# A change to a kernel

A Trainium2 kernel in raw Bass. Each change is traced through the code before it is run; then its result is given, and at the end why.

## The inputs

The reference program's inputs, by name, type and shape:

~~~text
dense_ctx: float32 [1024, 16]
ids: int32 [1024, 32]
tbl_0: float32 [1000, 16]
tbl_1: float32 [1250, 16]
tbl_2: float32 [1000, 16]
tbl_3: float32 [125000, 16]
tbl_4: float32 [1250, 16]
tbl_5: float32 [125000, 16]
tbl_6: float32 [1000, 16]
tbl_7: float32 [1250, 16]
tbl_8: float32 [1250, 16]
tbl_9: float32 [125000, 16]
tbl_10: float32 [12500, 16]
tbl_11: float32 [12500, 16]
tbl_12: float32 [125000, 16]
tbl_13: float32 [1250, 16]
tbl_14: float32 [125000, 16]
tbl_15: float32 [125000, 16]
tbl_16: float32 [12500, 16]
tbl_17: float32 [1250, 16]
tbl_18: float32 [1000, 16]
tbl_19: float32 [12500, 16]
tbl_20: float32 [12500, 16]
tbl_21: float32 [1250, 16]
tbl_22: float32 [1000, 16]
tbl_23: float32 [1250, 16]
tbl_24: float32 [1000, 16]
tbl_25: float32 [1250, 16]
tbl_26: float32 [1000, 16]
tbl_27: float32 [1250, 16]
tbl_28: float32 [12500, 16]
tbl_29: float32 [1250, 16]
tbl_30: float32 [1000, 16]
tbl_31: float32 [1250, 16]
W_top1: float32 [208, 512]
b_top1: float32 [512]
W_top2: float32 [512, 256]
b_top2: float32 [256]
W_top3: float32 [256, 1]
L0_rec_W0: float32 [32, 32, 64]
L0_rec_W1: float32 [32, 64, 64]
L0_rec_W2: float32 [32, 64, 64]
~~~

## The kernel

This version passes the check below. Parts that the changes do not touch are left out, as marked.

~~~python
from contextlib import ExitStack
import numpy as np
import concourse.bass as bass
from concourse import mybir
F32 = mybir.dt.float32
I32 = mybir.dt.int32
BF16 = mybir.dt.bfloat16
ALU = mybir.AluOpType
ACT = mybir.ActivationFunctionType
AX_X = mybir.AxisListType.X
B, M, D = 1024, 32, 16
H = 64
P = 128
NT = B // P
SIDES, BLOCKS, ROWS = 2, 2, 32
COLS = ROWS * D
WIDE = BLOCKS * COLS
TILES = M * H // P
TILES0 = 16 * M // P
F1, F2 = 512, 256
NCTX = 16
PARTS = 3
K3 = H + NCTX
A, Bs = 0, 1
QUADS, Q = 4, 32
SLOTS = M // QUADS
TURNS = 2
V, W, X = range(3)
ROTATIONS = np.array([[1, 2, 3, 4], [6, 9, 11, 14], [12, 13, 15, 16]])
GROUPS = 16
PER_GROUP = P // GROUPS
X_ROWS = M + M // 2
PITCH = B * D + 1088
E_SHIFT = (2, 3)
# ... lines 35 to 37 left out
WRAP = SLOTS
PHASES = [(0, 0, A), (0, 1, A), (0, 0, Bs), (0, 2, A), (0, 1, Bs)]
for _i in range(NT):
    PHASES += [(_i, 2, A)] if _i > 0 else []
    PHASES += [(_i + 1, 0, A)] if _i + 1 < NT else []
    PHASES += [(_i, 2, Bs)]
    if _i + 1 < NT:
        PHASES += [(_i + 1, 0, Bs), (_i + 1, 1, A), (_i + 1, 1, Bs)]
NUMBER = {ph: n for n, ph in enumerate(PHASES)}
def pool_share(i, layer, side):
    if layer == 0:
        return 0
    if i == 0:
        return 4 if (layer, side) == (1, A) else 3
    if i == NT - 1 or (i == NT - 2 and layer == 2):
        return 5
    return {(1, A): 4, (1, Bs): 4, (2, A): 3, (2, Bs): 2}[layer, side]
POOL_AT = {0: (), 2: (5, 10), 3: (4, 8, 11), 4: (3, 6, 9, 11), 5: (2, 4, 6, 8, 10)}
LATE_AT = (5, 7, 9, 11)
def tile_of(turn, slot):
    return turn * SLOTS + slot % 2 * (SLOTS // 2) + slot // 2
def steps_of(i, layer, side):
    if layer == 0:
        return [("dve", tile, bank, sb) for tile, bank, sb in (LAYER0_FIRST if (i, side) == (0, A) else LAYER0)]
    share = pool_share(i, layer, side)
    dve = [("dve", tile_of(turn, s), turn, s) for turn in range(TURNS)
           for s in range(SLOTS - share if turn == 0 else SLOTS)]
    pool = [("pool", tile_of(0, s), 0, s) for s in range(SLOTS - share, SLOTS)]
    out = []
    for k, step in enumerate(dve):
        at = POOL_AT[share] if (i, layer) != (0, 1) or side else LATE_AT
        while pool and at[share - len(pool)] == k:
            out.append(pool.pop(0))
        out.append(step)
    return out
STEPS = [steps_of(*ph) for ph in PHASES]
STEP_ENDS = np.cumsum([len(s) for s in STEPS]).tolist()
DVE_STEPS = [(n, k) for n, s in enumerate(STEPS) for k, step in enumerate(s) if step[0] == "dve"]
POOL_STEPS = [(n, k) for n, s in enumerate(STEPS) for k, step in enumerate(s) if step[0] == "pool"]
DVE_COUNT = {nk: c + 1 for c, nk in enumerate(DVE_STEPS)}
POOL_COUNT = {nk: c + 1 for c, nk in enumerate(POOL_STEPS)}
def step_count(n, k):
    return STEP_ENDS[n] - len(STEPS[n]) + k + 1
def last_use(n, bank):
    return max(DVE_COUNT[n, k] for k, step in enumerate(STEPS[n]) if step[0] == "dve" and step[2] == bank)
def slot_users(i, side, slot, who, count):
    return max([count[n, k] for layer in (1, 2) for n in [NUMBER[i, layer, side]]
                for k, step in enumerate(STEPS[n]) if step[0] == who and step[3] == slot], default=0)
RING, POOL_RING, ACCS, OUTS = 6, 4, 3, 2
IN_PHASE = {(0, 1, A): 0, (0, 2, A): 7, (0, 1, Bs): 7, (0, 2, Bs): 8, (1, 1, A): 5, (1, 1, Bs): 5}
EARLY = 20
def later_gathers():
    queue = [(j, m) for j in range(2, NT) for m in range(M)]
    out = {}
    at = 0
    for i, layer, side in PHASES:
        count = {0: 0, 1: (M - EARLY) // 2, 2: EARLY // 2}[layer]
        count = IN_PHASE.get((i, layer, side), 0 if i == 0 else count)
        out[i, layer, side] = queue[at:at + count]
        at += count
    return out
LATER = later_gathers()
SUM_ROWS = [(layer, side) for layer in range(3) for side in range(SIDES)]
LAST_IN3 = Bs * BLOCKS * ROWS
SUMS = {}
for _n, _ph in enumerate(PHASES[:-1]):
    SUMS.setdefault(next(m for m in range(_n + 1, len(PHASES)) if PHASES[m][1]), []).append(_ph)
def sums_after(n, k):
    at = {1: (8,), 2: (7, 9)}[len(SUMS[n])] if n in SUMS else ()
    return [SUMS[n][at.index(k)]] if k in at else []
SUMMED = [ph for n in sorted(SUMS) for ph in SUMS[n]] + [PHASES[-1]]
H1_AT, H2_AT, Y_AT = (1, Bs, 12), (2, A, 6), (2, A, 13)
PICKED = (((0, 2), (6, 24)), ((18, 22, 26, 30),), ((4, 8), (1,)), ((7, 17, 27),), ((13, 21, 29),), ((23, 25), (31,)))
PICKS = [(0, g) for g in range(6)] + [(1, g) for g in range(4)]
LINES, PER_LINE = 125, (8, 10)
MOST = max(PER_LINE)
WHOLE = 1.5 * 2 ** 23
SPREAD_AT = (0, 1, 2, 3, 0, 1, 4, 4, 4, 4)
ACC_AT = (0, 1, 2, 0, 1, 2, 1, 2, 1, 2)
HOTS = 3
PICKED_EVEN = 3
def earlier_user(banks, q):
    return max([k + 1 for k in range(q) if banks[k] == banks[q]], default=0)
ALL_PICKED = sorted(m for group in PICKED for run in group for m in run)
GATHERED = [[m for m in range(M) if m not in [t for j, g in PICKS if j == i for run in PICKED[g] for t in run]]
            for i in range(NT)]
FIRST_GATHERS = [[m for m in GATHERED[0] if m % 2 == odd] for odd in range(2)]
W0_LOADS = 12
LOADED_BY_ACT = (0, 2, 18, 22, 4, 8, 7, 13, 23, 25)
N_TOP_LOADS = 6
TURNED = ((0, 0, A),)
def build(nc, ids, ctx_t, tables, sel, ident, w0a, w0b, w0d, w1, w2, wt1, bt1, wt2, bt2, wt3, out):
    with ExitStack() as stack:
        def sb(name, shape, dt=F32):
            return stack.enter_context(nc.sbuf_tensor(name, shape, dt))
        def sem(name):
            return stack.enter_context(nc.semaphore(name))
        w0_sb = sb("w0_sb", [P, TILES0, H])
        w0d_sb = sb("w0d_sb", [P, H])
        w1_sb = sb("w1_sb", [P, TILES, H])
        w2_sb = sb("w2_sb", [P, TILES, H])
        wt1_sb = sb("wt1_sb", [P, 2, F1])
        wt2_sb = sb("wt2_sb", [P, F1 // P, F2])
        wt3_sb = sb("wt3_sb", [P, F2 // P])
        bt1_sb = sb("bt1_sb", [P, F1 // P])
        bt2_sb = sb("bt2_sb", [P, F2 // P])
        idx = sb("idx", [P, NT, M], I32)
        emb = sb("emb", [P, 2, M, D])
        x0rep = sb("x0rep", [P, X0_GROUPS, SLOTS, WIDE])
        lay = sb("lay", [P, SIDES, len(E_SHIFT), WIDE])
        squares = sb("squares", [P, SIDES, WIDE])
        xk_copy = sb("xk_copy", [P, SIDES, WIDE])
        z = sb("z", [P, RING, WIDE])
        z_pool = sb("z_pool", [P, POOL_RING, WIDE])
        quotient = sb("quotient", [P, len(PER_LINE), M])
        line = sb("line", [P, 2, len(PER_LINE), M], BF16)
        rest = sb("rest", [P, 2, len(PER_LINE), M])
        count_p = sb("count_p", [P, 1])
        count_j = sb("count_j", [P, MOST])
        ident_f = sb("ident_f", [P, P])
        ident_b = sb("ident_b", [P, P], BF16)
        mask = sb("mask", [P, 2, 4 * MOST])
        select = sb("select", [M // 2, P])
        from_row = sb("from_row", [M // 2, P])
        layer_out = sb("layer_out", [P, OUTS, COLS])
        row_sums = sb("row_sums", [P, 2, len(SUM_ROWS), ROWS])
        in12 = sb("in12", [P, P])
# ... lines 165 to 171 left out
        lines = flat[0:LINES, 0:lines_end].rearrange("p (t c) -> p t c", c=MOST * D)
        hots_end = lines_end + HOTS * COLS
        hots = flat[0:LINES, lines_end:hots_end].rearrange("p (k c) -> p k c", c=COLS)
        chosen = flat[:, hots_end:hots_end + 2 * COLS].rearrange("p (k c) -> p k c", c=COLS)
        def per_line(m):
            return tables[m].shape[0] // LINES
        def of_group(g):
            group = [m for run in PICKED[g] for m in run]
            n = per_line(group[0])
            return group, len(group), n, PER_LINE.index(n)
        w0a_sb, w0b_sb = [z[:, n, 0:TILES0 * H].rearrange("p (t k) -> p t k", t=TILES0) for n in range(2)]
        xk = stack.enter_context(nc.psum_tensor("xk", [P, TURNS, WIDE], F32))
        acc = stack.enter_context(nc.psum_tensor("acc", [P, ACCS, COLS], F32))
        top = stack.enter_context(nc.psum_tensor("top", [P, COLS], F32))
        def spread_bank(q):
            k = SPREAD_AT[q]
            return xk[:, k // 2, k % 2 * COLS:(k % 2 + 1) * COLS] if k < 4 else top
        w0ab_in = sem("w0ab_in")
        w0_summed = sem("w0_summed")
# ... lines 191 to 193 left out
        w0_in = sem("w0_in")
        w1_in = sem("w1_in")
        w2_in = sem("w2_in")
        top_in = sem("top_in")
# ... lines 198 to 225 left out
        xk_ready = [sem(f"xk_ready{turn}") for turn in range(TURNS)]
        half_filled = sem("half_filled")
        z_ready = sem("z_ready")
        z_pool_ready = sem("z_pool_ready")
        step_done = sem("step_done")
        acc_taken = sem("acc_taken")
        reduced = sem("reduced")
        cleared = sem("cleared")
# ... lines 234 to 250 left out
        x0_rows = nc.dram_tensor("x0_rows", (X_ROWS, PITCH), F32)
        w0_twice = nc.dram_tensor("w0_twice", (P // M, 2, M * TILES0 * H), F32).ap()
        w1_wrap = nc.dram_tensor("w1_wrap", (P, WRAP, H), F32)
        w2_wrap = nc.dram_tensor("w2_wrap", (P, WRAP, H), F32)
        block = stack.enter_context(nc.Block())
        def lays_before(i, side):
            return sum((j, 0, side) not in TURNED for j in range(i + 1))
        def copied_before(n):
            return sum(PHASES[m][1] < 2 for m in range(n + 1))
        def load_w0(queue, lo, hi):
            here_by = [0 * ROTATIONS[V], 0 * ROTATIONS[W], ROTATIONS[V], 0 * ROTATIONS[X]]
            there_by = [ROTATIONS[V], ROTATIONS[W], ROTATIONS[W], ROTATIONS[X]]
            for t, q in [divmod(n, P // M) for n in range(lo, hi)]:
                shift = int(there_by[t][q] - here_by[t][q])
                r = (shift - 1) // 2
                first = 0 if shift % 2 == 0 else 1
                start = int(first - here_by[t][q]) % M
                rows = w0_twice[q].rearrange("n (r t k) -> (n r) t k", r=M, t=TILES0)[start:start + M, t, :]
                tiles = w0_sb[r::PER_GROUP, 0:TILES0:TILES0 - 1, :] if shift % 2 == 0 else w0_sb[r::PER_GROUP, 1:3, :]
                queue.dma_start(tiles, rows.rearrange("(g e) k -> g e k", e=2)).then_inc(w0_in, 16)
        def make_wrap(queue, wrap, src, done):
            for at, t in ((0, TILES - WRAP // 2), (WRAP // 2, 0)):
                queue.dma_start(bass.AP(wrap, at * H, [[WRAP * H, P], [1, WRAP // 2 * H]]),
                                src[:, t:t + WRAP // 2, :].rearrange("p t k -> p (t k)")).then_inc(done, 16)
        def save_first(queue, odd):
            queue.wait_ge(gathered_first[odd], 16 * len(FIRST_GATHERS[odd]))
            queue.wait_ge(picked_out, PICKED_EVEN if odd == 0 else len(PICKED))
            for lo, hi, row in ((0, M, odd), (0, X_ROWS - M, M + odd)):
                dst = bass.AP(x0_rows, row * PITCH, [[D, P], [2 * PITCH, (hi - lo) // 2], [1, D]])
                queue.dma_start(dst, emb[:, 0, lo + odd:hi:2, :]).then_inc(saved_first[odd], 16)
        def load_lines(queue, by_act, g):
            for m in of_group(g)[0]:
                if (m in LOADED_BY_ACT) == by_act:
                    queue.dma_start(lines[:, ALL_PICKED.index(m), 0:per_line(m) * D],
                                    tables[m].rearrange("(p j) d -> p (j d)", p=LINES)).then_inc(lines_in[g], 16)
        @block.sync
        def _(sp):
# ... lines 288 to 296 left out
            for g in range(2, len(PICKED)):
                load_lines(sp, False, g)
            make_wrap(sp, w1_wrap, w1, w1_wrap_in)
            sp.dma_start(idx[:, 2:NT, :], ids[2 * P:B, :].rearrange("(t p) m -> p t m", p=P)).then_inc(idx_in, 16)
            def save_x0(i, lo, hi, row, done):
                dst = bass.AP(x0_rows, row * PITCH + i * P * D, [[D, P], [PITCH, hi - lo], [1, D]])
                sp.dma_start(dst, emb[:, i % 2, lo:hi, :]).then_inc(done, 16)
            def columns(i, side):
                return (i * SIDES + side) * WIDE
            def load_lay(i, side, n):
                src = bass.AP(x0_rows, E_SHIFT[n] * PITCH + columns(i, side),
                              [[2 * PITCH, GROUPS], [2 * PITCH, PER_GROUP], [1, WIDE]])
                sp.dma_start(lay[:, side, n, :], src).then_inc(lay_in[side][n], 16)
            def load_rows(i, side):
                if i == 0:
                    sp.wait_ge(cleared, 1)
                sp.dma_start(squares[0:M, side, :],
                             bass.AP(x0_rows, columns(i, side), [[PITCH, M], [1, WIDE]])).then_inc(rows_in[side], 16)
            def load_x0(i, side, slot):
                g = (i * SIDES + side) % X0_GROUPS
                src = bass.AP(x0_rows, slot * PITCH + columns(i, side),
                              [[2 * PITCH, GROUPS], [0, PER_GROUP], [1, WIDE]])
                sp.dma_start(x0rep[:, g, slot, :], src).then_inc(x0_in[g][slot], 16)
            def load_side(i, side):
                if i > 0:
                    sp.wait_ge(step_done, STEP_ENDS[NUMBER[i - 1, 0, side]])
                load_rows(i, side)
                load_lay(i, side, 0)
                if i > 0:
                    load_lay(i, side, 1)
                for slot in range(SLOTS):
                    bi, bs = divmod(i * SIDES + side - X0_GROUPS, SIDES)
                    if bi >= 0:
                        sp.wait_ge(z_ready, slot_users(bi, bs, slot, "dve", DVE_COUNT))
                        used = slot_users(bi, bs, slot, "pool", POOL_COUNT)
                        if used:
# ... lines 333 to 376 left out
        def _(pool):
            def gather(i, m, landed):
                pool.indirect_dma_start(
                    out=emb[:, i % 2, m, :], out_offset=None, in_=tables[m],
                    in_offset=bass.IndirectOffsetOnAxis(ap=idx[:, i, m:m + 1], axis=0),
                ).then_inc(landed, 16)
# ... lines 383 to 397 left out
            def gather_later(j, m):
                if m == 0:
                    if j == 2:
                        pool.wait_ge(idx_in, 16)
                        for odd in range(2):
                            pool.wait_ge(saved_first[odd], 32)
                    else:
                        pool.wait_ge(x0_saved[j % 2], 32 * ((j - 1) // 2))
                gather(j, m, gathered[j % 2])
            for n, (i, layer, side) in enumerate(PHASES):
# ... lines 408 to 412 left out
                for c, k in enumerate(mine):
# ... lines 414 to 419 left out
                    pool.wait_ge(x0_in[g % X0_GROUPS][slot], 16 * (g // X0_GROUPS + 1))
                    pool.wait_ge(xk_copied, copied_before(NUMBER[i, layer - 1, side]))
                    count = POOL_COUNT[n, k]
                    if count > POOL_RING:
                        pool.wait_ge(step_done, step_count(*POOL_STEPS[count - 1 - POOL_RING]))
                    pool.tensor_mul(z_pool[:, (count - 1) % POOL_RING, :], x0rep[:, g % X0_GROUPS, slot, :],
                                    xk_copy[:, side, :]).then_inc(z_pool_ready, 1)
        @block.tensor
        def _(pe):
            halves = [slice(n * H, (n + 1) * H) for n in range(2)]
            def keep_busy(count, at):
                for n in range(2 * count):
                    pe.matmul(at[halves[n % 2], :], w1_sb[:, 0, :],
                              w1_sb[:, 0:COLS // H, :].rearrange("p t k -> p (t k)"), start=True, stop=True)
            def columns_of(m, half):
                return slice(m * P + half * H, m * P + (half + 1) * H)
            def make_h1(i):
# ... lines 437 to 440 left out
                for m in range(F1 // P):
# ... lines 442 to 444 left out
                    for half in range(2):
                        last = pe.matmul(top[halves[half], m * P:(m + 1) * P], wt1_sb[0:K3, 1, columns_of(m, half)],
                                         in3[:], start=False, stop=True)
                last.then_inc(unit_ready, 1)
            def make_h2(i):
                pe.wait_ge(unit_taken, 3 * i + 1)
                for m in range(F2 // P):
                    for k in range(F1 // P):
                        for half in range(2):
                            last = pe.matmul(top[halves[half], m * P:(m + 1) * P], wt2_sb[:, k, columns_of(m, half)],
                                             h1[:, k, :], start=(k == 0), stop=(k == F1 // P - 1))
                last.then_inc(unit_ready, 1)
            def make_y(i):
                pe.wait_ge(unit_taken, 3 * i + 2)
                for k in range(F2 // P):
                    for half in range(2):
                        last = pe.matmul(top[halves[half], 0:1], h2[:, k, halves[half]], wt3_sb[:, k:k + 1],
                                         start=(k == 0), stop=(k == F2 // P - 1))
                last.then_inc(unit_ready, 1)
            def make_last():
                h1_bank = [xk[:, m // 2, m % 2 * COLS:m % 2 * COLS + P] for m in range(F1 // P)]
                h2_bank = [acc[:, (len(PHASES) + m) % ACCS, 0:P] for m in range(F2 // P)]
                pe.wait_ge(last_in12, 1)
                for m in range(F1 // P):
                    for half in range(2):
                        pe.matmul(h1_bank[m][halves[half], :], wt1_sb[:, 0, columns_of(m, half)], in12[:],
                                  start=True, stop=False)
                keep_busy(1, top)
# ... lines 473 to 475 left out
                for m in range(F1 // P):
                    for half in range(2):
                        op = pe.matmul(h1_bank[m][halves[half], :], wt1_sb[0:K3, 1, columns_of(m, half)], in3[:],
                                       start=False, stop=True)
                    op.then_inc(last_h1_made, 1)
                pe.wait_ge(acc_taken, len(PHASES) - 1)
                for k in range(F1 // P):
                    if k % 2 == 0:
                        pe.wait_ge(last_h1_act, k // 2 + 1)
                    else:
                        pe.wait_ge(last_h1_dve, k // 2 + 1)
                    for m in range(F2 // P):
                        for half in range(2):
                            op = pe.matmul(h2_bank[m][halves[half], :], wt2_sb[:, k, columns_of(m, half)], h1[:, k, :],
                                           start=(k == 0), stop=(k == F1 // P - 1))
                        if k == F1 // P - 1:
# ... lines 492 to 496 left out
            def spread_lines(q):
                i, g = PICKS[q]
                group, _, _, kind = of_group(g)
                pe.wait_ge(lines_known, i + 1)
                if earlier_user(SPREAD_AT, q):
                    pe.wait_ge(hot, earlier_user(SPREAD_AT, q))
                for t, m in enumerate(group):
                    op = pe.matmul(spread_bank(q)[0:LINES, t * P:(t + 1) * P],
                                   line[:, i, kind, m:m + 1].to_broadcast([P, LINES]), ident_b[:], start=True, stop=True)
                op.then_inc(spread, 1)
            def pick(q):
                _, g = PICKS[q]
                group, _, n, _ = of_group(g)
                pe.wait_ge(lines_in[g], 16 * len(group))
                pe.wait_ge(hot, q + 1)
                if earlier_user(ACC_AT, q):
                    pe.wait_ge(cleared_out, earlier_user(ACC_AT, q))
                for t, m in enumerate(group):
                    op = pe.matmul(acc[:, ACC_AT[q], t * n * D:(t + 1) * n * D], hots[:, q % HOTS, t * P:(t + 1) * P],
                                   lines[:, ALL_PICKED.index(m), 0:n * D], start=True, stop=True)
                op.then_inc(picked, 1)
            def turn_rows(odd):
                pe.wait_ge(gathered_first[odd], 16 * len(FIRST_GATHERS[odd]))
                pe.wait_ge(picked_out, PICKED_EVEN if odd == 0 else len(PICKED))
                if odd:
                    pe.wait_ge(rows_copied, 1)
                else:
                    pe.wait_ge(hot, 4)
                for d in range(D):
                    op = pe.matmul(xk[0:M // 2, 1, d * BLOCKS * ROWS:(d + 1) * BLOCKS * ROWS], emb[:, 0, odd:M:2, d], ident_f[:, 0:BLOCKS * ROWS],
                                   start=True, stop=True)
                op.then_inc(rows_turned, 1)
            def select_rows(layout):
                pe.wait_ge(rows_copied, layout + 1)
                if layout == 0:
                    pe.wait_ge(hot, 6)
                for c in range(BLOCKS):
                    for half in range(2):
                        op = pe.matmul(xk[halves[half], layout, c * COLS:(c + 1) * COLS], select[:, halves[half]],
                                       lay[0:M // 2, A, layout, c * COLS:(c + 1) * COLS], start=True, stop=True)
                op.then_inc(xk_ready[layout], 1)
            pe.wait_ge(constants, 4)
# ... lines 539 to 562 left out
            for n, (i, layer, side) in enumerate(PHASES):
                w = {0: w0_sb, 1: w1_sb, 2: w2_sb}[layer]
                bank = acc[:, n % ACCS, :]
                if (i, layer, side) == (0, 2, A):
                    pe.wait_ge(w2_in, 16 * 12)
                if n >= ACCS:
                    pe.wait_ge(acc_taken, n - ACCS + 1)
                else:
                    pe.wait_ge(cleared_out, max(q + 1 for q in range(len(PICKS)) if ACC_AT[q] == n))
                if n == 1:
                    pe.wait_ge(w1_in, 16 * 12)
                for k, (who, tile, _, _) in enumerate(STEPS[n]):
                    if i > 0 and (layer, side, k) == H1_AT:
                        make_h1(i - 1)
                    if i > 0 and (layer, side, k) == H2_AT:
                        make_h2(i - 1)
                    if i > 0 and (layer, side, k) == Y_AT:
                        make_y(i - 1)
                    if who == "pool":
                        src = z_pool[:, (POOL_COUNT[n, k] - 1) % POOL_RING, :]
                        pe.wait_ge(z_pool_ready, POOL_COUNT[n, k])
                    else:
                        src = z[:, (DVE_COUNT[n, k] - 1) % RING, :]
                        pe.wait_ge(z_ready, DVE_COUNT[n, k])
                    last = k == len(STEPS[n]) - 1
                    if layer == 0 and last:
                        pe.wait_ge(squares_ready, i * SIDES + side + 1)
                        for c in range(BLOCKS):
                            pe.matmul(bank[c * H:(c + 1) * H, :], w0d_sb[:],
                                      squares[:, side, c * COLS:(c + 1) * COLS],
                                      start=False, stop=False)
                    for c in range(BLOCKS):
                        mm = pe.matmul(bank[c * H:(c + 1) * H, :], w[:, tile, :], src[:, c * COLS:(c + 1) * COLS],
                                       start=(k == 0), stop=last)
                    mm.then_inc(step_done, 1)
            make_last()
        @block.scalar
        def _(act):
            def load_w(dst, src, tiles, done, pieces):
                half = SLOTS // 2
                for turn, lo, hi, h, t in pieces:
                    for odd in range(2):
                        at = turn * SLOTS + odd * half
                        rows = bass.AP(src, ((odd * H + h) * tiles + t) * H,
                                       [[(PER_GROUP * tiles + 1) * H, hi - lo], [tiles * H, PER_GROUP], [1, half * H]])
                        act.dma_start(dst[lo * PER_GROUP:hi * PER_GROUP, at:at + half, :].rearrange("p t k -> p (t k)"),
                                      rows).then_inc(done, 16)
            STRAIGHT = ((0, 0, 8, 0, 0), (0, 8, 12, 0, 8), (1, 0, 4, Q, 0), (1, 4, 12, 0, 4))
            WRAPPED = ((0, 12, 16, Q, 0), (1, 12, 16, 0, 0))
            def copy_rows(odd):
                act.wait_ge(rows_turned, odd + 1)
                act.activation(lay[0:M // 2, A, odd, :].rearrange("p (b d) -> p b d", d=D),
                               xk[0:M // 2, 1, :].rearrange("p (d b) -> p b d", d=D), ACT.Copy).then_inc(rows_copied, 1)
            for g in range(len(PICKED)):
                load_lines(act, True, g)
            act.wait_ge(cleared, 1)
            act.dma_start(w0d_sb[0:M, :], w0d).then_inc(w0d_in, 16)
            act.wait_ge(w0_twice_in, 32)
            load_w0(act, 0, 8)
            copy_rows(0)
            load_w0(act, 8, W0_LOADS)
            load_w(w1_sb, w1.tensor, TILES, w1_in, STRAIGHT[:2])
            save_first(act, 1)
            copy_rows(1)
            load_w(w1_sb, w1.tensor, TILES, w1_in, STRAIGHT[2:])
            def square(i, side):
                act.wait_ge(rows_in[side], 16 * (i + 1))
                of_side = squares[0:M, side, :]
                act.activation(of_side, of_side, ACT.Square).then_inc(squares_ready, 1)
            square(0, A)
            act.wait_ge(w1_wrap_in, 32)
            load_w(w1_sb, w1_wrap, WRAP, w1_in, WRAPPED)
            make_wrap(act, w2_wrap, w2, w2_wrap_in)
            def fill_first(n):
                if PHASES[n] in TURNED:
                    return
                i, layer, side = PHASES[n]
                if layer == 0 and n:
                    square(i, side)
                if n:
                    act.wait_ge(z_ready, last_use(n - 1, 0))
                if layer == 0:
                    act.wait_ge(lay_in[side][0], 16 * lays_before(i, side))
                    src = lay[:, side, 0, :]
                else:
                    act.wait_ge(xk_copied, copied_before(NUMBER[i, layer - 1, side]))
                    src = xk_copy[:, side, :]
                act.activation(xk[:, 0, :], src, ACT.Copy).then_inc(xk_ready[0], 1)
            def fill_first_at_once(n):
                i, layer, side = PHASES[n]
                bank = acc[:, (n - 1) % ACCS, :]
                act.wait_ge(step_done, STEP_ENDS[n - 1])
                for half in range(2):
                    op = act.activation(xk[half * H:(half + 1) * H, 0, 0:COLS], bank[0:H, :], ACT.Relu)
                op.then_inc(xk_ready[0], 1)
            def fill_second(n):
                if PHASES[n] in TURNED:
                    return
                i, layer, side = PHASES[n]
                if n:
                    act.wait_ge(z_ready, last_use(n - 1, 1))
                if layer == 0:
                    act.wait_ge(lay_in[side][1], 16 * lays_before(i, side))
                    act.activation(xk[:, 1, :], lay[:, side, 1, :], ACT.Copy).then_inc(xk_ready[1], 1)
                else:
                    act.wait_ge(xk_copied, copied_before(NUMBER[i, layer - 1, side]))
                    for q in range(QUADS):
                        other = q ^ 1
                        op = act.activation(xk[q * Q:(q + 1) * Q, 1, :],
                                            xk_copy[other * Q:(other + 1) * Q, side, :], ACT.Copy)
                    op.then_inc(xk_ready[1], 1)
            def evacuate(n):
                i, layer, side = PHASES[n]
                bank = acc[:, n % ACCS, :]
                act.wait_ge(step_done, STEP_ENDS[n])
                if n == 0:
                    act.wait_ge(half_filled, 1)
                if layer < 2:
                    for c in range(BLOCKS):
                        for half in range(2):
                            op = act.activation(xk_copy[half * H:(half + 1) * H, side, c * COLS:(c + 1) * COLS],
                                                bank[c * H:(c + 1) * H, :], ACT.Relu)
                    op.then_inc(xk_copied, 1)
                if n >= OUTS:
                    act.wait_ge(reduced, SUMMED.index(PHASES[n - OUTS]) + 1)
                act.activation(layer_out[:, n % OUTS, :], bank, ACT.Relu).then_inc(acc_taken, 1)
            def inputs(i, rows=range(len(SUM_ROWS))):
                if i > 0:
                    act.wait_ge(unit_ready, 3 * (i - 1) + 1)
                for row in rows:
                    layer, side = SUM_ROWS[row]
                    dst = in12[layer * H:(layer + 1) * H, :] if layer < 2 else in3[0:H, :]
                    act.wait_ge(reduced, SUMMED.index((i, layer, side)) + 1)
                    for c in range(BLOCKS):
                        at = (side * BLOCKS + c) * ROWS
                        op = act.activation(dst[:, at:at + ROWS], row_sums[c * H:(c + 1) * H, i % 2, row, :], ACT.Copy)
                if row == len(SUM_ROWS) - 1:
                    op.then_inc(inputs_in, 1)
                elif row == rows[-1]:
                    op.then_inc(last_in12, 1)
            def take_h1(i):
                if i == 0:
                    act.wait_ge(top_in, 16 * N_TOP_LOADS)
                act.wait_ge(unit_ready, 3 * i + 1)
                for m in range(F1 // P):
                    op = act.activation(h1[:, m, :], top[:, m * P:(m + 1) * P], ACT.Relu,
                                        bias=bt1_sb[:, m:m + 1])
                op.then_inc(unit_taken, 1)
            def take_h2(i):
                act.wait_ge(unit_ready, 3 * i + 2)
                for m in range(F2 // P):
                    op = act.activation(h2[:, m, :], top[:, m * P:(m + 1) * P], ACT.Relu,
                                        bias=bt2_sb[:, m:m + 1])
                op.then_inc(unit_taken, 1)
            def take_y(i):
                act.wait_ge(unit_ready, 3 * i + 3)
                if i > 0:
                    act.wait_ge(y_out, 16 * i)
                act.activation(y_sb[:], top[:, 0:1], ACT.Copy).then_inc(unit_taken, 1)
            taken = 0
            for n, (i, layer, side) in enumerate(PHASES):
                short = n > 0 and PHASES[n - 1][1] == 0
                before_top = PHASES[n - 1][0] - 1 if n > 0 and PHASES[n - 1][1:] == H2_AT[:2] else None
                if before_top == -1:
                    before_top = None
                before = n - 1 if not short else 0
                if layer:
                    before = max(before, NUMBER[i, layer - 1, side] + 1)
                if n == 1:
                    fill_first_at_once(n)
                while taken < before:
                    evacuate(taken)
                    taken += 1
                if n != 1:
                    fill_first(n)
                if i > 0 and (layer, side) == (2, A):
                    inputs(i - 1)
                if before_top is not None:
                    take_h2(before_top)
                fill_second(n)
                if n == 1:
                    act.wait_ge(x0_in[0][SLOTS - 1], 16)
                    load_w(w2_sb, w2.tensor, TILES, w2_in, STRAIGHT)
                    act.wait_ge(w2_wrap_in, 32)
                    load_w(w2_sb, w2_wrap, WRAP, w2_in, WRAPPED)
                    act.dma_start(in3[H:K3, :], ctx_t[:, 0:P]).then_inc(ctx_in, 16)
                if short:
                    while taken < n:
                        evacuate(taken)
                        taken += 1
                if (layer, side) == (2, A) and i > 0:
                    take_h1(i - 1)
                if before_top is not None:
                    take_y(before_top)
            while taken < len(PHASES) - 1:
                evacuate(taken)
                taken += 1
            inputs(NT - 1, range(len(SUM_ROWS) - 1))
            bank = acc[:, taken % ACCS, :]
            act.wait_ge(step_done, STEP_ENDS[taken])
            act.wait_ge(reduced, SUMMED.index(PHASES[taken - OUTS]) + 1)
            for n in range(2):
                cols = slice(n * COLS // 2, (n + 1) * COLS // 2)
                act.activation(layer_out[:, taken % OUTS, cols], bank[:, cols], ACT.Relu).then_inc(last_out, 1)
            act.wait_ge(last_summed, 2)
            act.activation(in3[0:H, LAST_IN3:LAST_IN3 + ROWS], row_sums[0:H, (NT - 1) % 2, len(SUM_ROWS) - 1, :], ACT.Copy
                           ).then_inc(last_in3_act, 1)
            for m in range(0, F1 // P, 2):
                act.wait_ge(last_h1_made, m + 1)
                act.activation(h1[:, m, :], xk[:, m // 2, 0:P], ACT.Relu, bias=bt1_sb[:, m:m + 1]
                               ).then_inc(last_h1_act, 1)
            act.wait_ge(last_h2_made, 1)
            act.activation(h2[:, 0, :], acc[:, len(PHASES) % ACCS, 0:P], ACT.Relu, bias=bt2_sb[:, 0:1]
                           ).then_inc(last_h2_act, 1)
            act.wait_ge(last_y_made, 1)
            act.activation(y_last[:], top[0:1, 0:P], ACT.Copy).then_inc(last_y_taken, 1)
        @block.vector
        def _(dve):
# ... lines 781 to 801 left out
            def find_lines(q):
                _, count, _, _ = of_group(PICKS[q][1])
                dve.wait_ge(spread, q + 1)
                if q >= HOTS:
                    dve.wait_ge(picked, q - HOTS + 1)
                dve.tensor_scalar(hots[:, q % HOTS, 0:count * P], spread_bank(q)[0:LINES, 0:count * P],
                                  count_p[0:LINES, 0:1], None, ALU.is_equal).then_inc(hot, 1)
            def run_of(tile, m):
                return tile[:, m[0]:m[-1] + 1:m[1] - m[0] if len(m) > 1 else 1]
            def find_rows(q):
                i, g = PICKS[q]
                _, _, n, kind = of_group(g)
                dve.wait_ge(rests_known, i + 1)
                at = 0
                for run in PICKED[g]:
                    shape = [P, len(run), n]
                    op = dve.tensor_tensor(mask[:, q % 2, at * n:(at + len(run)) * n].rearrange("p (t j) -> p t j", j=n),
                                           run_of(rest[:, i, kind], run).unsqueeze(2).to_broadcast(shape),
                                           count_j[:, 0:n].unsqueeze(1).to_broadcast(shape), ALU.is_equal)
                    at += len(run)
                op.then_inc(masked, 1)
            def clear_others(q):
                _, count, n, _ = of_group(PICKS[q][1])
                dve.wait_ge(picked, q + 1)
                dve.wait_ge(masked, q + 1)
                wide = count * n * D
                dve.tensor_tensor(chosen[:, q % 2, 0:wide].rearrange("p (r d) -> p r d", d=D),
                                  acc[:, ACC_AT[q], 0:wide].rearrange("p (r d) -> p r d", d=D),
                                  mask[:, q % 2, 0:count * n].unsqueeze(2).to_broadcast([P, count * n, D]), ALU.mult
                                  ).then_inc(cleared_out, 1)
            def take_rows(q):
                i, g = PICKS[q]
                _, count, n, _ = of_group(g)
                dve.wait_ge(cleared_out, q + 1)
                rows = chosen[:, q % 2, 0:count * n * D].rearrange("p (t j d) -> p t d j", j=n, d=D)
                at = 0
                for run in PICKED[g]:
                    op = dve.tensor_reduce(run_of(emb[:, i], run), rows[:, at:at + len(run)], AX_X, ALU.add)
                    at += len(run)
                op.then_inc(picked_out, 1)
            def pick_rows(q):
                clear_others(q)
                if q + 1 < len(PICKS):
                    find_rows(q + 1)
                if q + 2 < len(PICKS):
                    find_lines(q + 2)
                take_rows(q)
            dve.wait_ge(idx_first_in, 16)
            split_ids(0)
            find_lines(0)
            find_rows(0)
            find_lines(1)
            dve.wait_ge(w0ab_in, 32)
            dve.tensor_add(w0a_sb[:, 0:TILES0 - 1, :], w0a_sb[:, 0:TILES0 - 1, :], w0b_sb[:, 0:TILES0 - 1, :]
                           ).then_inc(w0_summed, 1)
            last = P - M
            dve.tensor_add(w0a_sb[0:last, TILES0 - 1, :], w0a_sb[0:last, TILES0 - 1, :],
                           w0b_sb[0:last, TILES0 - 1, :]).then_inc(w0_summed, 1)
            for q in range(7):
                if q == 3:
                    dve.wait_ge(idx_second_in, 16)
                    split_ids(1)
                pick_rows(q)
            dve.wait_ge(w0_twice_in, 32)
            between = {(0, 1): 7, (1, 0): 8, (1, 4): 9}
            def sum_over_d(phase):
                i, layer, side = phase
                n = NUMBER[phase]
                dve.wait_ge(acc_taken, n + 1)
                dve.tensor_reduce(row_sums[:, i % 2, SUM_ROWS.index((layer, side)), :],
                                  layer_out[:, n % OUTS, :].rearrange("p (b d) -> p b d", d=D), AX_X, ALU.add
                                  ).then_inc(reduced, 1)
            for n, (i, layer, side) in enumerate(PHASES):
                g = i * SIDES + side
                filled = [False, False]
                if n == 1:
                    pick_rows(between[1, 0])
                    dve.wait_ge(step_done, STEP_ENDS[0])
                    for half in range(2):
                        op = dve.tensor_single_scalar(xk[half * H:(half + 1) * H, 0, COLS:WIDE], acc[H:P, 0, :], 0.0, ALU.max)
                    op.then_inc(half_filled, 1)
                    dve.wait_ge(half_filled, 1)
                mine = [(k, step) for k, step in enumerate(STEPS[n]) if step[0] == "dve"]
                for c, (k, (_, _, bank, other)) in enumerate(mine):
                    count = DVE_COUNT[n, k]
                    if (n, k) in between and (n, k) != (1, 0):
                        pick_rows(between[n, k])
                    if count > RING:
                        dve.wait_ge(step_done, step_count(*DVE_STEPS[count - 1 - RING]))
                    if not filled[bank]:
                        dve.wait_ge(xk_ready[bank], n + 1)
                        filled[bank] = True
                    if layer < 2:
                        dve.wait_ge(x0_in[g % X0_GROUPS][other], 16 * (g // X0_GROUPS + 1))
                    src = x0rep[:, g % X0_GROUPS, other, :]
                    dve.tensor_mul(z[:, (count - 1) % RING, :], xk[:, bank, :], src).then_inc(z_ready, 1)
                    for phase in sums_after(n, c):
                        sum_over_d(phase)
            n = len(PHASES) - 1
            sums = row_sums[:, (NT - 1) % 2, len(SUM_ROWS) - 1, :]
            for half in range(2):
                dve.wait_ge(last_out, half + 1)
                rows = layer_out[:, n % OUTS, half * COLS // 2:(half + 1) * COLS // 2]
                dve.tensor_reduce(sums[:, half * ROWS // 2:(half + 1) * ROWS // 2],
                                  rows.rearrange("p (b d) -> p b d", d=D), AX_X, ALU.add).then_inc(last_summed, 1)
            dve.wait_ge(last_summed, 2)
            dve.tensor_copy(in3[0:H, LAST_IN3 + ROWS:LAST_IN3 + 2 * ROWS], sums[H:P, :]).then_inc(last_in3_dve, 1)
            for m in range(1, F1 // P, 2):
                dve.wait_ge(last_h1_made, m + 1)
                dve.tensor_scalar(h1[:, m, :], xk[:, m // 2, COLS:COLS + P], bt1_sb[:, m:m + 1], 0.0, ALU.add, ALU.max
                                  ).then_inc(last_h1_dve, 1)
            dve.wait_ge(last_h2_made, 2)
            dve.tensor_scalar(h2[:, 1, :], acc[:, (len(PHASES) + 1) % ACCS, 0:P], bt2_sb[:, 1:2], 0.0, ALU.add, ALU.max
                              ).then_inc(last_h2_dve, 1)
def kernel(**inputs):
# ... lines 917 to 920 left out
    row = np.arange(M)
    pick = np.zeros((M, TILES + 1 + len(ROTATIONS), P), np.float32)
    for p in range(P):
        for t in range(TILES):
            pick[2 * t + p // H, t, p] = 1
        pick[p % M, TILES, p] = 1
        for r in range(len(ROTATIONS)):
            pick[(p + ROTATIONS[r, p // M]) % M, TILES + 1 + r, p] = 1
    sel = np.concatenate([pick] * PARTS).astype(ml_dtypes.bfloat16)
    here_by = np.stack([0 * ROTATIONS[V], 0 * ROTATIONS[W], ROTATIONS[V], 0 * ROTATIONS[X]])
    there_by = ROTATIONS[[V, W, W, X]]
    assert sorted((there_by - here_by).ravel()) == list(range(1, 17)) and (there_by - here_by)[-1, -1] == 16
    here = (row + here_by[:, :, None]) % M
    there = (row + there_by[:, :, None]) % M
    w0 = f["L0_rec_W0"]
    as_w0 = lambda w: np.ascontiguousarray(w.reshape(TILES0, P, H).transpose(1, 0, 2))
    as_w = lambda w: np.ascontiguousarray(w.reshape(TILES, P, H).transpose(1, 0, 2))
    arrays = {
        "ids": f["ids"],
# ... lines 940 to 945 left out
        "w0d": np.ascontiguousarray(w0[row, row]),
        "w1": as_w(f["L0_rec_W1"]),
        "w2": as_w(f["L0_rec_W2"]),
        "wt1": f["W_top1"],
# ... lines 950 to 955 left out
    ap = {n: nc.dram_tensor(n, a.shape, mybir.dt.from_np(a.dtype), kind="ExternalInput").ap()
          for n, a in arrays.items()}
    out = nc.dram_tensor("y", (NT, P), F32, kind="ExternalOutput").ap()
    build(nc, ap["ids"], ap["ctx_t"], [ap[f"tbl_{m}"] for m in range(M)], ap["sel"], ap["ident"], ap["w0a"],
          ap["w0b"], ap["w0d"], ap["w1"], ap["w2"], ap["wt1"], ap["bt1"], ap["wt2"], ap["bt2"], ap["wt3"], out)
    r = run_bass_kernel_spmd(nc, [arrays], core_ids=[0])
    return r.results[0]["y"].reshape(B, 1)
~~~

## The check

Each version is built for the chip and then run in the instruction-level simulator with its race detector on. The run must end, and the outputs must be finite and agree with the reference within bounds. A version can fail by a data race, a semaphore race, a deadlock, NaN or inf, wrong values, a read of memory that it has not written, or a refusal by the build. The simulator fills memory that was never written with NaN and refuses most reads of bytes that still belong to an earlier tile. The race detector takes semaphore waits and drains, with what follows from them, as order. Queue order serves between TensorE's matmuls and transposes, except in the row-tile case below; on another engine it does not order a compute instruction's write after an earlier compute instruction's read, whatever the distance. It also counts as data races, when nothing orders them, two engines on one PSUM bank and 32-partition quadrant, reads included; two matmuls from different row tiles of one tiling mode into one bank and quadrant; and two Pool instructions in which different Q7 cores both read or both write the same 16 partitions, the cores being counted from each operand's start partition. A wait on an engine's compute instruction covers its earlier compute instructions. Most reads of SBUF or PSUM bytes last written under another tensor's name are refused, padding included.

## Change 1, to the kernel above

~~~diff
--- before.py
+++ after.py
@@ -126,6 +126,7 @@
 LOADED_BY_ACT = (0, 2, 18, 22, 4, 8, 7, 13, 23, 25)
 N_TOP_LOADS = 6
 TURNED = ((0, 0, A),)
+AT_ONCE = {NUMBER[i, layer, side]: NUMBER[i, layer - 1, side] for i, layer, side in ((0, 1, A), (0, 2, A), (0, 2, Bs))}
 def build(nc, ids, ctx_t, tables, sel, ident, w0a, w0b, w0d, w1, w2, wt1, bt1, wt2, bt2, wt3, out):
     with ExitStack() as stack:
         def sb(name, shape, dt=F32):
@@ -621,10 +622,9 @@
             load_w0(act, 0, 8)
             copy_rows(0)
             load_w0(act, 8, W0_LOADS)
-            load_w(w1_sb, w1.tensor, TILES, w1_in, STRAIGHT[:2])
             save_first(act, 1)
             copy_rows(1)
-            load_w(w1_sb, w1.tensor, TILES, w1_in, STRAIGHT[2:])
+            load_w(w1_sb, w1.tensor, TILES, w1_in, STRAIGHT)
             def square(i, side):
                 act.wait_ge(rows_in[side], 16 * (i + 1))
                 of_side = squares[0:M, side, :]
@@ -649,9 +649,10 @@
                     src = xk_copy[:, side, :]
                 act.activation(xk[:, 0, :], src, ACT.Copy).then_inc(xk_ready[0], 1)
             def fill_first_at_once(n):
-                i, layer, side = PHASES[n]
-                bank = acc[:, (n - 1) % ACCS, :]
-                act.wait_ge(step_done, STEP_ENDS[n - 1])
+                made = AT_ONCE[n]
+                bank = acc[:, made % ACCS, :]
+                act.wait_ge(step_done, STEP_ENDS[made])
+                act.wait_ge(z_ready, last_use(n - 1, 0))
                 for half in range(2):
                     op = act.activation(xk[half * H:(half + 1) * H, 0, 0:COLS], bank[0:H, :], ACT.Relu)
                 op.then_inc(xk_ready[0], 1)
@@ -671,21 +672,26 @@
                         op = act.activation(xk[q * Q:(q + 1) * Q, 1, :],
                                             xk_copy[other * Q:(other + 1) * Q, side, :], ACT.Copy)
                     op.then_inc(xk_ready[1], 1)
-            def evacuate(n):
+            HALVED = sorted(AT_ONCE.values())
+            def keep(n):
                 i, layer, side = PHASES[n]
                 bank = acc[:, n % ACCS, :]
                 act.wait_ge(step_done, STEP_ENDS[n])
-                if n == 0:
-                    act.wait_ge(half_filled, 1)
                 if layer < 2:
                     for c in range(BLOCKS):
                         for half in range(2):
                             op = act.activation(xk_copy[half * H:(half + 1) * H, side, c * COLS:(c + 1) * COLS],
                                                 bank[c * H:(c + 1) * H, :], ACT.Relu)
                     op.then_inc(xk_copied, 1)
+            def give_out(n):
                 if n >= OUTS:
                     act.wait_ge(reduced, SUMMED.index(PHASES[n - OUTS]) + 1)
-                act.activation(layer_out[:, n % OUTS, :], bank, ACT.Relu).then_inc(acc_taken, 1)
+                if n in HALVED:
+                    act.wait_ge(half_filled, HALVED.index(n) + 1)
+                act.activation(layer_out[:, n % OUTS, :], acc[:, n % ACCS, :], ACT.Relu).then_inc(acc_taken, 1)
+            def evacuate(n):
+                keep(n)
+                give_out(n)
             def inputs(i, rows=range(len(SUM_ROWS))):
                 if i > 0:
                     act.wait_ge(unit_ready, 3 * (i - 1) + 1)
@@ -728,18 +734,27 @@
                 before = n - 1 if not short else 0
                 if layer:
                     before = max(before, NUMBER[i, layer - 1, side] + 1)
-                if n == 1:
-                    fill_first_at_once(n)
-                while taken < before:
+                late = n > 1 and n in AT_ONCE
+                while taken < (before - 1 if late else 0):
                     evacuate(taken)
                     taken += 1
-                if n != 1:
+                if n in AT_ONCE:
+                    fill_first_at_once(n)
+                if late:
+                    keep(taken)
+                while taken < before and not late:
+                    evacuate(taken)
+                    taken += 1
+                if n not in AT_ONCE:
                     fill_first(n)
                 if i > 0 and (layer, side) == (2, A):
                     inputs(i - 1)
                 if before_top is not None:
                     take_h2(before_top)
                 fill_second(n)
+                if late:
+                    give_out(taken)
+                    taken += 1
                 if n == 1:
                     act.wait_ge(x0_in[0][SLOTS - 1], 16)
                     load_w(w2_sb, w2.tensor, TILES, w2_in, STRAIGHT)
@@ -876,11 +891,15 @@
                 filled = [False, False]
                 if n == 1:
                     pick_rows(between[1, 0])
-                    dve.wait_ge(step_done, STEP_ENDS[0])
+                if n in AT_ONCE:
+                    made = AT_ONCE[n]
+                    dve.wait_ge(step_done, STEP_ENDS[made])
+                    dve.wait_ge(z_ready, last_use(n - 1, 0))
                     for half in range(2):
-                        op = dve.tensor_single_scalar(xk[half * H:(half + 1) * H, 0, COLS:WIDE], acc[H:P, 0, :], 0.0, ALU.max)
+                        op = dve.tensor_single_scalar(xk[half * H:(half + 1) * H, 0, COLS:WIDE], acc[H:P, made % ACCS, :], 0.0, ALU.max)
                     op.then_inc(half_filled, 1)
-                    dve.wait_ge(half_filled, 1)
+                    halves = sorted(AT_ONCE).index(n) + 1
+                    dve.wait_ge(half_filled, halves)
                 mine = [(k, step) for k, step in enumerate(STEPS[n]) if step[0] == "dve"]
                 for c, (k, (_, _, bank, other)) in enumerate(mine):
                     count = DVE_COUNT[n, k]
~~~

### Trace

1. The hunks, in order.
 - `AT_ONCE` is new and maps a phase to the phase that made its input.
 - The `w1_sb` loads: the first two STRAIGHT pieces move behind `copy_rows(1)` (semaphore `w1_in`).
 - `fill_first_at_once` takes its bank from `AT_ONCE` and adds a `z_ready` wait. It reads acc, writes `xk[:,0,0:COLS]`, and increments `xk_ready[0]`.
 - `evacuate` is split into `keep` (acc to `xk_copy`, `xk_copied`) and `give_out` (acc to `layer_out`, `acc_taken`). The `half_filled` wait moves from the front of `evacuate` into `give_out`.
 - The ACT phase loop is reordered for late phases.
 - DVE fills `xk[:,0,COLS:WIDE]` from `acc[H:P, made % ACCS]` for every phase in `AT_ONCE`, with `half_filled` values 1 to 3.

2. Phase numbers. PHASES begins 0=(0,0,A), 1=(0,1,A), 2=(0,0,Bs), 3=(0,2,A), 4=(0,1,Bs), 5=(1,0,A), 6=(0,2,Bs), 7=(1,0,Bs). So `AT_ONCE` = {1:0, 3:1, 6:4}, `HALVED` = [0,1,4], and the acc banks read are 0, 1 and 1. All are in range.

3. Weight loads. Does `w1_in` still reach 16*12? STRAIGHT has 4 pieces of 2 DMAs, which gives 8, and WRAPPED has 2 of 2, which gives 4. The total is 12. PE waits for the full 192, so the order inside does not matter. `save_first` and `copy_rows` wait on gathers, picks and turned rows, none of which needs w1 from this queue. Harmless.

4. Writes into `xk[:,0,:]`. One turn is 1024 fp32, two banks. ACT writes columns 0 to 511 (bank 0) and DVE writes 512 to 1023 (bank 1), so the two engines do not share a bank. The old contents are read by DVE multiplies of phase n-1, and both sides now have `wait_ge(z_ready, last_use(n - 1, 0))`. For n=3 that covers phase 2's turn-0 steps, and for n=6 phase 5's. Turn 1 lies in other banks. The overwrite is ordered.

5. Readiness of the new contents. DVE waits `half_filled` for 1, 2, 3 at n=1, 3, 6, then `xk_ready[0] >= n+1`. Each phase still gives exactly one increment of `xk_ready[0]`, because `fill_first` is skipped for members of `AT_ONCE`. The half-filling operands start at partitions 0 or 64, have one PSUM tensor input and an fp32 output, which is legal.

6. ACT loop by hand.
 - n=1: `late` is false and `before` = max(0, 1) = 1. The order is fill at once, `evacuate(0)`, `fill_second(1)`; taken=1.
 - n=2: before=1, nothing to evacuate.
 - n=3: `before` = NUMBER[0,1,A]+1 = 2 and `late` is true. The loop to before-1 = 1 does nothing. Fill from bank 1, `keep(1)`, `fill_second(3)`, `give_out(1)`, taken=2. Then `short` runs `evacuate(2)`, taken=3.
 - n=4: before=3, none. n=5: `evacuate(3)`, taken=4.
 - n=6: before=5. Fill from phase 4's bank, `keep(4)`, `fill_second(6)`, `give_out(4)`, taken=5.
 `keep(taken)` names the made phase in both late cases.

7. Can the later `give_out` deadlock? `give_out(1)` needs `half_filled` 2, which DVE posts at the start of phase 3 after step_done of phase 1 and its own phase 2 multiplies. DVE's sum of phase 1 comes at c=7 of phase 3. That is after five turn-0 DVE steps (share 3), so turn 1 needs `xk_ready[1] >= 4` from `fill_second(3)`, issued before `give_out(1)`. `evacuate(2)` needs phase 0 reduced, done in phase 1. PE phase 6 needs `acc_taken` 4, reached at ACT n=5; phase 7 needs 5, reached by `give_out(4)`, which needs phase 2 reduced, done in phase 3. No cycle appears.

8. Reuse of an acc bank. PE phase 3 overwrites bank 0 after `acc_taken >= 1`. `give_out(0)` waits `half_filled >= 1` before that increment, so DVE's read of bank 0 is finished. The same holds for bank 1 with values 2 and 3.

9. The reads of the made bank. During the fills ACT reads `bank[0:H, :]`, quadrants 0 and 1, while DVE reads `acc[H:P, made % ACCS, :]`, quadrants 2 and 3. These are disjoint. Next on ACT is `keep(made)`, whose c=1 turn reads `bank[c * H:(c + 1) * H, :]`, partitions 64 to 127 of the same bank. Is anything between it and DVE's read? `keep` waits only `step_done >= STEP_ENDS[n]`. The old `if n == 0: act.wait_ge(half_filled, 1)` stood exactly before these reads and is gone from there. The new wait sits in `give_out`, after them.

10. Can an indirect path order them? At n=1, ACT's preceding waits are step_done of phase 0 and z_ready of phase 0, both satisfied before DVE's half-fill. In the other direction, DVE before its half-fill runs `pick_rows(8)`, waiting on `picked`, `masked`, `rests_known` and `cleared_out`, then step_done of phase 0 and its own z_ready of phase 0. None of these follows from ACT's `keep(0)`, whose only signal is `xk_copied`. At n=3, DVE waits on step_done of phase 1 and its own z_ready, while ACT keeps phase 1 with no wait on `half_filled` 2. At n=6 it is the same with phase 4. The two reads are unordered three times.

11. Does a read against a read matter? The Trainium skill's page on PSUM (Partial Sum Buffer) states that two engines on one bank and quadrant collide, ScalarE read with VectorE read included, with error status and wrong data. The check counts it as a data race. Once the half-fills are both released by the same step_done, ACT reaches its c=1 reads after two fill activations and two c=0 ones, while DVE's reads can still be under way.

12. Weighing. Counts, values, overwrites and progress all hold. The lasting fault is the `half_filled` wait that no longer precedes `keep`'s reads of partitions 64 to 127. It is met first at phase 1 on acc bank 0, ACT against DVE, and again on bank 1 at phases 3 and 6. No printed line orders the pair, so the forecast is a data race by PSUM bank conflict.

Verdict before the run: it fails with a data race (chance of passing: 6 in 100).

### Result

The version failed with a data race.

~~~text
PsumBankConflict: PSUM bank conflict (core 0): Activation READ(acc) and the earlier DVE READ(acc) both use PSUM bank 4, partitions 64-95, and nothing orders them: the earlier instruction is DVE instruction #74 and engine Activation is only synchronized with DVE instructions through #68.
Prior Instruction I-5084 : DVE TensorScalarPtr out=[dt.float32@xk_set+131584:[[2048, 64], [1, 512]]] in=[dt.float32@acc_set+98304:[[1536, 64], [1, 512]], 0] op0=AluOpType.max reverse0=False op1=AluOpType.bypass reverse1=False apply_transpose=False is_tensor_scalar_addr=False is_scalar_tensor_tensor=False is_tensor_tensor_scan=False negate_second_output=False  update:S[half_filled]++1
Current Instruction I-4007 : ACT Activation out=[dt.float32@xk_copy_set+512:[[2048, 64], [1, 512]]] in=[dt.float32@acc_set+98304:[[1536, 64], [1, 512]], 0, 1, 0] func=ActivationFunctionType.Relu 
~~~

## Trying a fix

Steps 9 to 11 found this fault. PSUM bank 4 is `acc` bank 0, at partitions 64-95: DVE #74 (I-5084) is the half-fill in phase 1, and I-4007 is the first c=1 read in `keep(0)`. The `half_filled` wait must precede `keep`'s reads for every phase in `HALVED`.

~~~diff
--- before.py
+++ after.py
@@ -678,4 +678,6 @@
                 bank = acc[:, n % ACCS, :]
                 act.wait_ge(step_done, STEP_ENDS[n])
+                if n in HALVED:
+                    act.wait_ge(half_filled, HALVED.index(n) + 1)
                 if layer < 2:
                     for c in range(BLOCKS):
@@ -687,6 +689,4 @@
                 if n >= OUTS:
                     act.wait_ge(reduced, SUMMED.index(PHASES[n - OUTS]) + 1)
-                if n in HALVED:
-                    act.wait_ge(half_filled, HALVED.index(n) + 1)
                 act.activation(layer_out[:, n % OUTS, :], acc[:, n % ACCS, :], ACT.Relu).then_inc(acc_taken, 1)
             def evacuate(n):
~~~

Values 1, 2 and 3 now hold `keep(0)`, `keep(1)` and `keep(4)` behind DVE's reads, and `give_out` follows each `keep` on ACT. The earlier wait could deadlock, but each half-fill needs only the made phase and DVE's work of phase n-1, whose fills ACT has already issued; `fill_second(n)` comes later for both. The left-out lines could still hide a second fault past phase 1, which keeps a modest risk. Chance of passing: 89 in 100.

The patched version passed the check.

The run passed, so the earlier wait orders all three `keep` reads without a deadlock; the version was not run on a chip. The patch cures the fault. It gives up overlap of DVE's half-fill with `keep`'s c=0 reads, which use other quadrants. The forecast's "needs only the made phase" omits `pick_rows(8)` at n=1, and "whose fills ACT has already issued" fails there: phase 0 is in `TURNED`, so TensorE's `select_rows` fills it.

## Why change 1 failed

Two engines may not use one bank and quadrant at once, reads included: the stated check and the Trainium skill's PSUM page both say so. Before the change, `if n == 0: act.wait_ge(half_filled, 1)` kept these reads apart. That page measures a collision error and wrong read data for ScalarE against VectorE reads, so a run on a chip would be harmed whenever they overlap; this kernel on a chip is not run.

The trace in hindsight. The forecast was right, and for the right cause. Step 9 decided it by comparing the c=1 reads in `keep` with DVE's half-fill; step 10 ruled out an indirect order. The same pattern on bank 1 at phases 3 and 6 was never reached by the failing run; it is read from the code, and the repair covers all three through `HALVED.index(n) + 1`. The patched version bears out steps 3, 4, 7 and 8 in the simulator: no other race or deadlock appeared. Step 3's claim that the gathers, picks and turned rows need no w1 rested partly on left-out lines, such as the TensorE lines 539 to 562 before the phase loop; the passing run bears it out.

To carry over. When a function that drains a PSUM bank is split and its semaphore wait moves to the second part, check every read left in the first part, by bank and 32-partition quadrant, against the other engine's reads as well as its writes.
